# A change to a kernel

A Trainium2 kernel in raw Bass for eight cores. Each change is traced through the code before it is run; then its result is given, and at the end why.

## The inputs

From the reference program:

~~~python
kernel_name = 'mk_metaformer_d1_conv_nhwc512_r4_8652d1'
~~~

The reference program's inputs, by name, type and shape, before any split over the cores:

~~~text
x: float32 [32, 56, 56, 128]
L0_conv_w1: float32 [1, 1, 128, 64]
L0_conv_g1: float32 [64]
L0_conv_b1: float32 [64]
L0_conv_m1: float32 [64]
L0_conv_v1: float32 [64]
L0_conv_w2: float32 [3, 3, 2, 64]
L0_conv_g2: float32 [64]
L0_conv_b2: float32 [64]
L0_conv_m2: float32 [64]
L0_conv_v2: float32 [64]
L0_conv_w3: float32 [1, 1, 64, 128]
L0_conv_g3: float32 [128]
L0_conv_b3: float32 [128]
L0_conv_m3: float32 [128]
L0_conv_v3: float32 [128]
L0_ffn_Wa: float32 [3, 40, 40]
L0_ffn_ba: float32 [3, 40]
L0_ffn_Ws: float32 [3, 40, 40]
L0_ffn_bs: float32 [3, 40]
~~~

## The kernel

This version passes the check below. Parts that the changes do not touch are left out, as marked.

~~~python
from contextlib import ExitStack
import numpy as np
import concourse.bass as bass
from concourse import mybir
F32 = mybir.dt.float32
BF16 = mybir.dt.bfloat16
ALU = mybir.AluOpType
ACT = mybir.ActivationFunctionType
AX_X = mybir.AxisListType.X
P = 128
CORES = 8
BATCH_ALL, HEIGHT, WIDTH, C = 32, 56, 56, 128
BATCH = BATCH_ALL // CORES
CM = 64
HALF = CM // 2
PAIRS = BATCH // 2
NJ, NQ = 7, 8
NPAIR = (NJ + 1) // 2
NK, NO = 4, 2
RING = HEIGHT // (NK * NO)
GROUPS = PAIRS * RING
NT = NJ * P
NH = NT // NO
WPAD = 2
WROW = NJ * NQ * 2
WSLOT = WPAD + WROW
WLEN = RING * NK * WSLOT + 2 * WPAD
WIN_ROWS = (1, 2, 0, 3)
GE = 40
UNITS = 3
U0 = GE + 1
U1 = GE + 2
FW = 32
FB = UNITS * FW
NB = 3
NOUT = 6
H1_COL = (0, 3 * P, 2 * P)
YROWS = 32
YSTEP = 11
NIBBLE = 16
BN_EPS = 0.001
LN1_EPS, LN2_EPS = 1e-6, 1e-5
ROUND = float(2 ** 23)
BIG = float(2 ** 100)
F_NIB, F_HI, F_MID, F_LO, F_ONE, F_OFF = 0, 9, 15, 19, 21, 24
BEHIND = 5
ACT_TILES, ACT_FIRST, FIRST = 3, 2, 5
LAST_FREE = 3
FIRST_TILES = 4
WARM = 8
KEEP_WARM = 5
STEPS = GROUPS + 12
FILLED, FEATURED, DRAINS, LAST_ROWS, LAST_CONV = 6, 9, 14, 17, 19
N_VAR = 1
N_LN = N_VAR + 4
N_RS = 3
N_FEAT = 17
F_READ = 5
N_PICK = 2
N_POST = 8
K_ID, K_W16, K_IOTA, K_EPS, K_NHALF, K_PART = 0, 128, 176, 192, 206, 207
K_END = K_PART + 3
E_BN = K_END
E_W1 = E_BN + 4 * 4
EARLY = E_W1 + CM
L_V2 = 0
L_W3 = L_V2 + 2 * 3 * 2 * HALF
L_L0 = L_W3 + C
L_L1 = L_L0 + 2 * 2 * U0
L_L2 = L_L1 + 2 * UNITS * U1
LATE = L_L2 + (2 * NB - 1) * YROWS
def build(nc, x, early, late, out):
    ctx = ExitStack()
    with ctx:
        def sb(name, shape, dt=F32):
            return ctx.enter_context(nc.sbuf_tensor(name, shape, dt))
        def sem(name):
            return ctx.enter_context(nc.semaphore(name))
        early_sb = sb("early_sb", [P, EARLY])
        late_sb = sb("late_sb", [P, LATE])
        kc = early_sb[:, 0:K_END]
        bn_sb = early_sb[:, E_BN:E_W1].rearrange("p (n s) -> p n s", s=4)
        w1_sb = early_sb[:, E_W1:EARLY]
        v2_sb = late_sb[:, L_V2:L_W3].rearrange("p (h d m) -> p h d m", h=2, d=3)
        w3_raw = late_sb[:, L_W3:L_L0]
        l0_raw = late_sb[0:FB, L_L0:L_L1]
        l1_sb = late_sb[0:UNITS * U0, L_L1:L_L2].rearrange("p (s n) -> p s n", s=2)
        l2_sb = late_sb[0:UNITS * U1, L_L2:LATE].rearrange("p (b n) -> p b n", n=YROWS)
# ... lines 89 to 99 left out
        ident = kc[:, K_ID:K_ID + P]
        first_hit = kc[:, K_W16:K_W16 + 3 * NIBBLE]
        iota1 = kc[:, K_IOTA:K_IOTA + NIBBLE]
        eps = kc[:, K_EPS:K_EPS + 2 * NJ]
        neg_half = kc[:, K_NHALF:K_NHALF + 1]
# ... lines 105 to 123 left out
        flags = sb("flags", [P, NJ, 64], BF16)
        hits = sb("hits", [P, NJ, 3 * NIBBLE], BF16)
        first_bf = sb("first_bf", [P, 3 * NIBBLE], BF16)
        best = sb("best", [P, NJ, 3])
        some = sb("some", [P, NJ, 3])
# ... lines 129 to 133 left out
        yt_sb = sb("yt_sb", [NB * YROWS, P])
        both = sb("both", [P, 2, NJ, 3, 2])
        ysel = sb("ysel", [P, 2, NJ, 3])
        yclip = sb("yclip", [P, 2, NJ, 3])
        active = sb("active", [P, 2, NJ])
        yround = sb("yround", [P, 2, NJ, 2])
        target = sb("target", [P, 2, NJ, 2])
        hot = sb("hot", [P, 2, NJ, 2, NIBBLE])
        pt = ctx.enter_context(nc.psum_tensor("pt", [P, 1024], F32))
        p3 = ctx.enter_context(nc.psum_tensor("p3", [P, 1024], F32))
        p1 = ctx.enter_context(nc.psum_tensor("p1", [P, 512], F32))
        p2 = ctx.enter_context(nc.psum_tensor("p2", [P, 512], F32))
        ph0 = ctx.enter_context(nc.psum_tensor("ph0", [P, 512], F32))
        pm = ctx.enter_context(nc.psum_tensor("pm", [P, 512], F32))
        pyt = p1[0:NB * YROWS, 0:P]
        py = pt[:, NT:NT + NB * YROWS]
# ... lines 150 to 185 left out
        z_act_ready = sem("z_act_ready")
        pick_steps = sem("pick_steps")
        post_steps = [sem(f"post_steps{n}") for n in range(2)]
        BN3_DIAG = 3
        CONV3_SETUP = BN3_DIAG + 1 + 2 * NO
        N_SETUP = CONV3_SETUP + 9 + UNITS + 2
        N_BN = 5
        N_CLEARED = 7
        BN_SCALE1, BN_SCALE2, BN_SCALE3 = 0, 2, 3
        def at(g, count, stage, *part):
            if 0 <= g < count:
                stage(g, *part)
        def act_tiles(g):
            return ACT_FIRST if 1 <= g < FIRST else ACT_TILES
        def feature_rows(g):
            return (p2 if g >= GROUPS - LAST_FREE else ph0)[0:FB, 0:NB * P // 2].bitcast(BF16)
        def layer0_bank(g, c):
            if c == 2 and g == GROUPS - 1:
                return p3[:, 0:512]
            return p3[:, 512:1024] if c == 1 and g >= GROUPS - LAST_FREE else ph0
        def layer1_rows(g, c):
            if g == GROUPS - 1:
                bank, first, n = ((p2, 2 * P, 2 * P), (pm, 2 * P, 2 * P), (ph0, 0, P))[c]
            else:
                bank, first, n = ((p1, 0, 2 * P), (pm, 2 * P, 2 * P), (pm, P, P))[c]
            return bank[0:UNITS * U1, first:first + n]
        with nc.Block() as block:
            @block.sync
            def _(sp):
                def load(g):
                    pair, v = divmod(g, RING)
                    if g >= RING:
                        sp.wait_ge(x1_steps, 2 * (g - RING + 1))
                    if g == 0:
                        sp.dma_start(x_sb[:, v, 0:FIRST_TILES].rearrange("p j c -> p (j c)"), x[g, :, 0:C * FIRST_TILES]).then_inc(x_begun, 16)
                        sp.dma_start(x_sb[:, v, FIRST_TILES:NJ].rearrange("p j c -> p (j c)"), x[g, :, C * FIRST_TILES:NT]).then_inc(x_loaded[v], 16)
                        return
                    if g == 1:
                        sp.wait_ge(x_begun, 16)
                    elif g < 5:
                        sp.wait_ge(x_loaded[g - 2], 16)
                    if g == 4:
                        sp.dma_start(late_sb[:], late).then_inc(late_loaded, 16)
                    sp.dma_start(x_sb[:, v].rearrange("p j c -> p (j c)"), x[g]).then_inc(x_loaded[v], 16)
                def copy_rows(g):
                    pair, v = divmod(g, RING)
                    sp.wait_ge(win_ready, 2 * g + 2)
                    k = NK * v
                    n = NK - 1 if v == RING - 1 else NK
                    sp.dma_start(win[CM:CM + HALF, :, WSLOT * (k + 1):WSLOT * (k + 1 + n)],
                                 win[HALF:CM, :, WSLOT * k:WSLOT * (k + n)]).then_inc(rows_copied[v], 16)
                    n = 1 if v == 0 else 0
                    sp.dma_start(win[CM + HALF:P, :, WSLOT * (k - 1 + n):WSLOT * (k + NK - 1)],
                                 win[0:HALF, :, WSLOT * (k + n):WSLOT * (k + NK)]).then_inc(rows_copied[v], 16)
                def store(g):
                    pair, v = divmod(g, RING)
                    sp.wait_ge(post_steps[g % 2], N_POST * (g // 2 + 1))
                    sp.dma_start(out[g], o_sb[:, v].rearrange("p j c -> p (j c)")).then_inc(out_stored[v], 16)
                for step in range(STEPS):
                    if step < FILLED:
                        at(step, GROUPS, load)
                        at(step - 4, GROUPS, copy_rows)
                    elif step < DRAINS:
                        at(step - 4, GROUPS, copy_rows)
                        at(step, GROUPS, load)
                        at(step - 11, GROUPS, store)
                    else:
                        at(step - 4, GROUPS, copy_rows)
                        at(step - 11, GROUPS, store)
                for v in range(RING):
                    sp.wait_ge(out_stored[v], 16 * PAIRS)
            @block.tensor
            def _(pe):
                def warm_up(_):
                    for n in range(WARM):
                        nc.tensor.matmul(pm[:].rearrange("p (n c) -> p n c", c=P), ones[:], ones[:, None, :].to_broadcast([P, 4, P]),
                                         start=True, stop=True)
                def keep_warm(_):
                    nc.tensor.matmul(pm[:, 0:2 * P].rearrange("p (n c) -> p n c", c=P), ones[:], ones[:, None, :].to_broadcast([P, 2, P]),
                                     start=True, stop=True)
                pe.wait_ge(rings_cleared, 1)
                warm_up(0)
                pe.wait_ge(early_loaded, 16)
                def spread_conv3(_):
                    pe.wait_ge(setup_steps, BN3_DIAG)
                    nc.tensor.matmul(p3[:, 0:2 * C], ones[:], diag[:], start=True, stop=True).then_inc(bn3_psum, 1)
                def transpose(g):
                    v = g % RING
                    pe.wait_ge(z_ready, g + 1)
                    pe.wait_ge(z_act_ready, g + 1)
                    if g >= 1:
                        pe.wait_ge(zt_ready, g)
                    shown = g - 8
                    if shown >= 0:
                        pe.wait_ge(pick_steps, N_PICK * shown + 1)
                    for j in range(NJ):
                        last = nc.tensor.transpose(pt[:, P * j:P * j + P], z_sb[:, v, j], ident)
                    last.then_inc(zt_psum, 1)
                def conv1(g):
# ... lines 285 to 288 left out
                    if g >= 6:
                        pe.wait_ge(h1_ready, 2 * (g - 6) + 1)
                    shown = min(g - 7, GROUPS - 1)
                    if shown >= 0:
                        pe.wait_ge(yt_ready, shown + 1)
# ... lines 294 to 322 left out
                def conv3(g):
                    v = g % RING
                    pe.wait_ge(h2_ready, 2 * (g + 1))
                    if g == 0:
                        pe.wait_ge(setup_steps, CONV3_SETUP)
                    if g >= 1:
                        pe.wait_ge(x1_steps, 2 * g - 1)
                    for j in range(NJ):
                        for o in range(NO):
                            last = nc.tensor.matmul(p3[CM * o:CM * o + CM, P * j:P * j + P], h2_sb[:, j, o], w3_sb[:, o],
                                                    start=True, stop=True)
                    last.then_inc(c3_psum, 1)
# ... lines 335 to 347 left out
                def cols(c):
                    return (0, 2 * P) if c < 2 else (2 * P, P)
# ... lines 350 to 365 left out
                def layer1(g, c):
                    if c == 0 and 1 <= g < GROUPS - 1:
                        pe.wait_ge(yt_ready, g)
                    if c == (2 if g == GROUPS - 1 else 1) and g >= 1:
                        pe.wait_ge(h1_ready, 2 * g)
                    pe.wait_ge(h0_ready, 3 * g + c + 1)
                    lo, n = cols(c)
                    for p in range(2):
                        last = nc.tensor.matmul(layer1_rows(g, c), l1_sb[:, p], h0_sb[:, c, n * p:n * p + n],
                                                start=(p == 0), stop=(p == 1))
                    last.then_inc(h1_psum, 1)
# ... lines 377 to 402 left out
                def outputs(g):
                    v = g % RING
                    pe.wait_ge(yt_ready, g + 1)
                    if g >= 1:
                        pe.wait_ge(pick_steps, N_PICK * (g - 1) + 1)
                    t = min(g + 7, GROUPS - 1)
                    if t >= 0:
                        pe.wait_ge(zt_ready, t + 1)
                    nc.tensor.transpose(py, yt_sb[:], ident[0:NB * YROWS, 0:NB * YROWS]).then_inc(y_psum, 1)
                for step in range(STEPS):
# ... lines 413 to 455 left out
                    elif step == LAST_CONV:
# ... lines 457 to 465 left out
                        at(step - 8, GROUPS, layer1, 1)
                    elif step == LAST_CONV + 1:
                        at(step - 8, GROUPS, layer0, 0)
                        at(step - 8, GROUPS, layer0, 1)
# ... lines 470 to 474 left out
                        at(step - 8, GROUPS, layer1, 1)
                    elif step == LAST_CONV + 2:
                        at(step - 8, GROUPS, features)
                        at(step - 9, GROUPS, layer1, 2)
# ... lines 479 to 485 left out
                        at(step - 8, GROUPS, layer1, 1)
                    elif step == LAST_CONV + 3:
                        layer2_last(0)
                        layer2_last(1)
                        at(step - 9, GROUPS, outputs)
            @block.scalar
            def _(act):
# ... lines 493 to 495 left out
                def zt_out(g):
                    v = g % RING
                    act.wait_ge(zt_psum, g + 1)
                    if g >= RING:
                        act.wait_ge(c1_psum, g - RING + 1)
                    nc.scalar.copy(zt_sb[:, v].rearrange("p j t -> p (j t)"), pt[:, 0:NT]).then_inc(zt_ready, 1)
# ... lines 502 to 515 left out
                def h2_out(g):
                    v = g % RING
                    act.wait_ge(c2_psum, g + 1)
                    if g >= 1:
                        act.wait_ge(c3_psum, g)
                    for o in range(NO):
                        rows = slice(CM * o, CM * o + CM)
                        nc.scalar.activation(h2_sb[rows, :, o].rearrange("p j (a k) -> p j a k", k=NK),
                                             p2[rows, 0:NH].rearrange("p (k j a) -> p j a k", k=NK, j=NJ), ACT.Relu,
                                             scale=bn_scale[rows, BN_SCALE2:BN_SCALE2 + 1],
                                             bias=bn_bias[rows, BN_SCALE2:BN_SCALE2 + 1]).then_inc(h2_ready, 1)
                def normalise_act(g, part):
                    v = g % RING
                    if part == 0:
                        act.wait_ge(rs_steps, N_RS * (g + 1))
                        if g >= RING:
                            act.wait_ge(x1_steps, 2 * (g - RING + 1))
                    for j in range(act_tiles(g) - 1) if part == 0 else range(act_tiles(g) - 1, act_tiles(g)):
                        last = nc.scalar.activation(z_sb[:, v, j], x_sb[:, v, j], ACT.Identity,
                                                    scale=rs_sb[:, v, 0, j:j + 1], bias=rs_sb[:, v, 1, j:j + 1])
                    if part == 1:
                        last.then_inc(z_act_ready, 1)
                def ft_out(g):
                    v = g % RING
                    act.wait_ge(ft_psum, g + 1)
                    if g >= 2:
                        act.wait_ge(h0_psum, 3 * (g - 1))
                    nc.scalar.copy(ft_sb[:, g % 2], feature_rows(g)).then_inc(ft_ready, 1)
                def h0_out(g, c):
                    v = g % RING
                    n = 4 * P if c < 2 else 2 * P
                    act.wait_ge(h0_psum, 3 * g + c + 1)
                    if g >= 1:
                        act.wait_ge(h1_psum, 3 * (g - 1) + c + 1)
                    nc.scalar.activation(h0_sb[:, c, 0:n], layer0_bank(g, c)[0:UNITS * U0, 0:n], ACT.Relu).then_inc(h0_ready, 1)
                def h1_out(g, part):
                    if g == GROUPS - 1:
                        bank, first, lo, n = ((p2, 2 * P, 0, 2 * P), (ph0, 0, 2 * P, P), (pm, 2 * P, 3 * P, 2 * P))[part]
                        act.wait_ge(h1_psum, 3 * g + part + 1)
                    else:
                        bank, first, lo, n = ((p1, 0, 0, 2 * P), (pm, P, 2 * P, 3 * P))[part]
                        act.wait_ge(h1_psum, 3 * g + (1, 3)[part])
                    if g >= 1:
                        act.wait_ge(yt_psum, g)
                    nc.scalar.activation(h1_sb[:, lo:lo + n], bank[0:UNITS * U1, first:first + n], ACT.Relu).then_inc(h1_ready, 1)
                def yt_out(g):
                    v = g % RING
                    act.wait_ge(yt_psum, g + 1)
                    if g >= 1:
                        act.wait_ge(y_psum, g)
                    nc.scalar.copy(yt_sb[:], pyt).then_inc(yt_ready, 1)
                def roots(n):
                    w = n % RING
                    act.wait_ge(ln_steps, N_LN * n + N_VAR)
                    nc.scalar.activation(std[:], veps[:, w], ACT.Sqrt).then_inc(std_ready, 1)
                for step in range(STEPS):
# ... lines 572 to 582 left out
                    elif step < LAST_ROWS:
# ... lines 584 to 598 left out
                        if step < LAST_ROWS - 1:
                            at(step - 8, GROUPS, h1_out, 1)
                    elif step < LAST_CONV:
                        at(step - 8, GROUPS, ft_out)
                        at(step - 5, GROUPS, h2_out)
# ... lines 604 to 609 left out
                        at(step - 8, GROUPS, h0_out, 2)
                    elif step == LAST_CONV:
                        at(step - 8, GROUPS, ft_out)
                        at(step - 9, GROUPS, h1_out, 1)
# ... lines 614 to 618 left out
                        at(step - 7, GROUPS, ft_out)
                    elif step == LAST_CONV + 1:
                        at(step - 2, GROUPS + BEHIND, roots)
                        at(step - 8, GROUPS, h0_out, 0)
# ... lines 623 to 626 left out
                        at(step - 8, GROUPS, h0_out, 2)
                    elif step == LAST_CONV + 2:
                        at(step - 8, GROUPS, ft_out)
                        at(step - 9, GROUPS, h1_out, 1)
# ... lines 631 to 636 left out
                        at(step - 8, GROUPS, h1_out, 2)
                    elif step == LAST_CONV + 3:
                        at(step - 9, GROUPS, yt_out)
            @block.gpsimd
            def _(pool):
                nc.gpsimd.memset(ones[:], 1.0).then_inc(rings_cleared, 1)
                pads = win[:, :, WSLOT:-WSLOT - 2 * WPAD].rearrange("p h (k a) -> p h k a", a=WSLOT)[:, :, :, 0:WPAD]
                nc.gpsimd.memset(pads, 0.0).then_inc(rings_cleared, 1)
                nc.gpsimd.memset(win[:, :, 0:WSLOT], 0.0).then_inc(rings_cleared, 1)
                nc.gpsimd.memset(win[:, :, -WSLOT - 2 * WPAD:], 0.0).then_inc(rings_cleared, 1)
                nc.gpsimd.memset(feat[:], 0.0).then_inc(rings_cleared, 1)
                nc.gpsimd.memset(h2_sb[:], 0.0).then_inc(rings_cleared, 1)
                nc.gpsimd.memset(l0_sb[:], 0.0).then_inc(rings_cleared, 1)
                pool.wait_ge(early_loaded, 16)
                gain, shift, mean, var = (bn_sb[:, n] for n in range(4))
                nc.gpsimd.tensor_scalar(bn_tmp[:], var, 1.0, BN_EPS, ALU.mult, ALU.add).then_inc(bn_folded, 1)
                pool.wait_ge(bn_folded, 1)
                nc.gpsimd.tensor_tensor(bn_bias[:], bn_tmp[:], neg_half.to_broadcast([P, 4]), ALU.pow).then_inc(bn_folded, 1)
                pool.wait_ge(bn_folded, 2)
                nc.gpsimd.tensor_tensor(bn_scale[:], bn_bias[:], gain, ALU.mult).then_inc(bn_folded, 1)
                pool.wait_ge(bn_folded, 3)
                nc.gpsimd.tensor_tensor(bn_tmp[:], bn_scale[:], mean, ALU.mult).then_inc(bn_folded, 1)
                pool.wait_ge(bn_folded, 4)
                nc.gpsimd.tensor_tensor(bn_bias[:], shift, bn_tmp[:], ALU.subtract).then_inc(bn_folded, 1)
                def scales(n):
                    w = n % RING
                    pool.wait_ge(ln_steps, N_LN * (n + 1))
                    nc.gpsimd.tensor_scalar(rs_sb[:, w, 3].rearrange("p (n j) -> p n j", n=2), stats[:, w, :, 0:NJ, 1], -1.0, 1.0,
                                            ALU.mult, ALU.mult).then_inc(rs_steps, 1)
                    nc.gpsimd.tensor_scalar(rs_sb[:, w, 2], rs_sb[:, w, 0], 1.0, 1.0, ALU.mult, ALU.add).then_inc(rs_steps, 1)
                    pool.wait_ge(rs_steps, N_RS * n + 1)
                    nc.gpsimd.tensor_tensor(rs_sb[:, w, 1], rs_sb[:, w, 0], rs_sb[:, w, 3], ALU.mult).then_inc(rs_steps, 1)
                def base_pool(g, part):
                    v = g % RING
                    w = (v + BEHIND) % RING
                    if part == 0:
                        pool.wait_ge(rs_steps, N_RS * (g + BEHIND + 1))
                        pool.wait_ge(feat_steps, N_FEAT * g + F_READ)
                    half = NJ // 2
                    for j in range(half) if part == 0 else range(half, NJ):
                        last = nc.gpsimd.tensor_scalar(o_sb[:, v, j], o_sb[:, v, j], rs_sb[:, w, 2, NJ + j:NJ + j + 1],
                                                       rs_sb[:, w, 1, NJ + j:NJ + j + 1], ALU.mult, ALU.add)
                    if part == 1:
                        last.then_inc(base_ready, 1)
                def normalise(g):
                    v = g % RING
                    pool.wait_ge(rs_steps, N_RS * (g + 1))
                    if g >= RING:
                        pool.wait_ge(x1_steps, 2 * (g - RING + 1))
                    pool.nop(nofuse=True)
                    for j in range(act_tiles(g), NJ):
                        last = nc.gpsimd.tensor_scalar(z_sb[:, v, j], x_sb[:, v, j], rs_sb[:, v, 0, j:j + 1],
                                                       rs_sb[:, v, 1, j:j + 1], ALU.mult, ALU.add)
                    last.then_inc(z_ready, 1)
                for step in range(STEPS):
                    if step < FILLED:
                        at(step, GROUPS + BEHIND, scales)
                        at(step, GROUPS, normalise)
                    elif step < DRAINS:
                        at(step - 8, GROUPS, base_pool, 1)
                        at(step, GROUPS + BEHIND, scales)
                        at(step, GROUPS, normalise)
                        at(step - 7, GROUPS, base_pool, 0)
                    elif step == DRAINS:
                        at(step - 8, GROUPS, base_pool, 1)
                        at(step, GROUPS + BEHIND, scales)
                        at(step - 7, GROUPS, base_pool, 0)
                        at(step - 7, GROUPS, base_pool, 1)
                    else:
                        at(step, GROUPS + BEHIND, scales)
                        if step < DRAINS + 3:
                            for part in range(2):
                                base_pool(2 * step - 22, part)
                            for part in range(2):
                                base_pool(2 * step - 21, part)
                        else:
                            at(step - 5, GROUPS, base_pool, 0)
                            at(step - 5, GROUPS, base_pool, 1)
            @block.vector
            def _(dve):
                nc.vector.memset(warm[:], 1.0).then_inc(warm_ready, 1)
                nc.vector.memset(stats[:], 0.0).then_inc(setup_steps, 1)
                dve.wait_ge(setup_steps, 1)
                def fold_conv3(_):
                    dve.wait_ge(bn_folded, N_BN)
                    nc.vector.tensor_scalar(diag[:, 0:C], ident, bn_scale[:, BN_SCALE3:BN_SCALE3 + 1], None, ALU.mult).then_inc(setup_steps, 1)
                    nc.vector.tensor_scalar(diag[:, C:2 * C], ident, bn_bias[:, BN_SCALE3:BN_SCALE3 + 1], None, ALU.mult).then_inc(setup_steps, 1)
                def split_conv3(_):
                    k = BN3_DIAG
                    dve.wait_ge(late_loaded, 16)
                    dve.wait_ge(rings_cleared, N_CLEARED)
                    dve.wait_ge(bn3_psum, 1)
                    nc.vector.tensor_tensor(w3_sb[:], w3_raw[:, None, :].to_broadcast([P, NO, C]),
                                            p3[:, None, 0:C].to_broadcast([P, NO, C]), ALU.mult).then_inc(setup_steps, 1)
                    dve.wait_ge(setup_steps, k + 1)
                    for o in range(NO):
                        row = CM * (1 - o)
                        nc.vector.tensor_copy(w3_sb[row:row + 1, o], p3[row:row + 1, C:2 * C]).then_inc(setup_steps, 1)
                        nc.vector.memset(h2_sb[row:row + 1, :, o], 1.0).then_inc(setup_steps, 1)
                def split_layer0(_):
                    k = CONV3_SETUP
                    nc.vector.tensor_copy(ident_bf[:], ident).then_inc(setup_steps, 1)
                    nc.vector.tensor_copy(first_bf[:], first_hit).then_inc(setup_steps, 1)
                    dve.wait_ge(rings_cleared, N_CLEARED)
                    ones_cols = feat[:].rearrange("p v (t f) -> p v t f", f=FW)[:, :, 0:NJ, F_ONE:F_ONE + 3]
# ... lines 742 to 747 left out
                    dve.wait_ge(setup_steps, k + 4)
                    nc.vector.tensor_tensor(wide[:], src, part[:, 0], ALU.subtract).then_inc(setup_steps, 1)
                    dve.wait_ge(setup_steps, k + 5)
                    nc.vector.tensor_copy(part[:, 1], wide[:]).then_inc(setup_steps, 1)
                    dve.wait_ge(setup_steps, k + 6)
                    nc.vector.tensor_tensor(part[:, 2], wide[:], part[:, 1], ALU.subtract).then_inc(setup_steps, 1)
                    dve.wait_ge(setup_steps, k + 7)
                    nc.vector.tensor_scalar(wide[:], part[:, 0], pick[0], None, ALU.mult).then_inc(setup_steps, 1)
                    dve.wait_ge(setup_steps, k + 8)
                    nc.vector.scalar_tensor_tensor(wide[:], part[:, 1], pick[1], wide[:], ALU.mult, ALU.add).then_inc(setup_steps, 1)
                    dve.wait_ge(setup_steps, k + 9)
                    to = [(FW * t, l0_sb[FW * t:FW * t + FW, 0:2, :, U0 * t:U0 * t + U0].rearrange("p a s n -> p (a s) n"), 0, 4) for t in range(UNITS)]
                    to += [(0, l0_sb[0:FW, 2, :, U0 * a:U0 * a + U0], 2 * a, 2) for a in range(2)]
                    for row, dst, first, n in to:
                        rows, cols = slice(row, row + FW), slice(U0 * first, U0 * (first + n))
                        nc.vector.scalar_tensor_tensor(dst, part[rows, 2, cols].rearrange("p (s n) -> p s n", n=U0), pick[2][rows],
                                                       wide[rows, cols].rearrange("p (s n) -> p s n", n=U0),
                                                       ALU.mult, ALU.add).then_inc(setup_steps, 1)
                def pair_of(tiles, i):
                    if 2 * i + 1 < NJ:
                        return tiles[:, 2 * i:2 * i + 2].rearrange("p t c -> p c t")
                    return tiles[:, 2 * i, :, None].to_broadcast([P, C, 2])
                def stats1(g, i):
                    pair, v = divmod(g, RING)
                    if g == 0 and i == 0:
                        dve.wait_ge(x_begun, 16)
                    if i == (FIRST_TILES // 2 if g == 0 else 0):
                        dve.wait_ge(x_loaded[v], 16 * (pair + 1))
                    last = nc.vector.bn_stats(stats[:, v, 0, 2 * i:2 * i + 2].rearrange("p t s -> p (t s)"), pair_of(x_sb[:, v], i))
                    if i == NPAIR - 1:
                        last.then_inc(stats1_taken, 1)
                def stats2(g, i):
                    v = g % RING
                    if i == 0:
                        dve.wait_ge(x1_steps, 2 * (g + 1))
                    last = nc.vector.bn_stats(stats[:, (v + BEHIND) % RING, 1, 2 * i:2 * i + 2].rearrange("p t s -> p (t s)"),
                                              pair_of(o_sb[:, v], i))
                    if i == NPAIR - 1:
                        last.then_inc(stats2_taken, 1)
                def moments(n):
                    w = n % RING
                    if n == 0:
                        dve.wait_ge(early_loaded, 16)
                    dve.wait_ge(stats1_taken, min(n, GROUPS - 1) + 1)
                    if n >= BEHIND:
                        dve.wait_ge(stats2_taken, n - BEHIND + 1)
                    if n >= RING:
                        dve.wait_ge(z_ready, n - RING + 1)
                        dve.wait_ge(z_act_ready, n - RING + 1)
                    nc.vector.scalar_tensor_tensor(veps[:, w].rearrange("p (n j) -> p n j", n=2), stats[:, w, :, 0:NJ, 2], 1.0 / C,
                                                   eps.rearrange("p (n j) -> p n j", n=2), ALU.mult, ALU.add).then_inc(ln_steps, 1)
                def inverse(n, part):
                    w = n % RING
# ... lines 801 to 810 left out
                    else:
                        dve.wait_ge(ln_steps, k + 3)
                        old = n - RING - BEHIND
                        if old >= 0:
                            dve.wait_ge(base_ready, old + 1)
                        nc.vector.scalar_tensor_tensor(rs_sb[:, w, 0], near_one[:], 1.5, inv[:], ALU.add, ALU.mult).then_inc(ln_steps, 1)
                def residual(g, part):
                    pair, v = divmod(g, RING)
                    z = z_sb[:, v].rearrange("p j c -> p (j c)")
                    if part == 0:
                        dve.wait_ge(c3_psum, g + 1)
                        nc.vector.tensor_tensor(z, p3[:, 0:NT], z, ALU.add).then_inc(x1_steps, 1)
                    else:
                        dve.wait_ge(x1_steps, 2 * g + 1)
                        if g >= RING:
                            dve.wait_ge(out_stored[v], 16 * pair)
                        nc.vector.scalar_tensor_tensor(o_sb[:, v].rearrange("p j c -> p (j c)"), z, 0.0, x_sb[:, v].rearrange("p j c -> p (j c)"),
                                                       ALU.max, ALU.add).then_inc(x1_steps, 1)
                def features(g, part):
                    v = g % RING
# ... lines 831 to 834 left out
                    def spread(ap, n):
                        return ap[:, :, :, None].to_broadcast([P, NJ, ap.shape[2], n])
                    def each(ap, n):
                        return ap[:, :, None].to_broadcast([P, NJ, n])
                    if part == 0:
                        dve.wait_ge(ln_steps, N_LN * (g + BEHIND + 1))
                        nc.vector.tensor_tensor(tvar[:], veps[:, w, NJ:], rs_sb[:, w, 0, NJ:], ALU.mult).then_inc(feat_steps, 1)
                        nc.vector.scalar_tensor_tensor(cen[:], each(stats[:, w, 1, 0:NJ, 1], 2), -1.0, o_sb[:, v, :, 45:47], ALU.mult, ALU.add).then_inc(feat_steps, 1)
                    elif part == 1:
                        dve.wait_ge(feat_steps, k + 1)
                        nc.vector.scalar_tensor_tensor(thr[:], tvar[:], 0.5, stats[:, w, 1, 0:NJ, 1], ALU.mult, ALU.add).then_inc(feat_steps, 1)
                        dve.wait_ge(feat_steps, k + 2)
                        nc.vector.tensor_tensor(yv[:], cen[:], each(rs_sb[:, w, 0, NJ:], 2), ALU.mult).then_inc(feat_steps, 1)
# ... lines 848 to 855 left out
                    elif part == 3:
                        if g == 0:
                            dve.wait_ge(setup_steps, N_SETUP)
                        dve.wait_ge(feat_steps, k + 5)
                        nc.vector.tensor_tensor(hits[:], flags[:, :, NIBBLE:64], first_bf[:, None, :].to_broadcast([P, NJ, 3 * NIBBLE]),
                                                ALU.mult).then_inc(feat_steps, 1)
                        dve.wait_ge(feat_steps, k + 6)
                        nc.vector.tensor_tensor(rest[:], yv[:], f[:, :, F_HI:F_MID:3], ALU.subtract).then_inc(feat_steps, 1)
                        if g >= RING:
                            dve.wait_ge(pick_steps, N_PICK * (g - RING + 1))
                        nc.vector.tensor_tensor(m[:, :, 0], flags[:, :, 0], flags[:, :, 1], ALU.mult).then_inc(feat_steps, 1)
                    elif part == 4:
                        dve.wait_ge(feat_steps, k + 7)
                        nc.vector.tensor_reduce(best[:], hits[:].rearrange("p t (a n) -> p t a n", n=NIBBLE), AX_X, ALU.min).then_inc(feat_steps, 1)
                        dve.wait_ge(feat_steps, k + 8)
                        nc.vector.tensor_copy(f[:, :, F_MID:F_LO].rearrange("p t (a n) -> p t a n", n=2), spread(rest[:], 2)).then_inc(feat_steps, 1)
                        dve.wait_ge(feat_steps, k + 9)
                        nc.vector.tensor_tensor(notadd[:], flags[:, :, 0], m[:, :, 0], ALU.subtract).then_inc(feat_steps, 1)
                    elif part == 5:
                        dve.wait_ge(feat_steps, k + 10)
                        nc.vector.tensor_scalar(some[:], best[:], 0.0, None, ALU.is_lt).then_inc(feat_steps, 1)
                        dve.wait_ge(feat_steps, k + 11)
                        nc.vector.tensor_tensor(f[:, :, F_LO:F_ONE], rest[:], f[:, :, F_MID:F_LO:2], ALU.subtract).then_inc(feat_steps, 1)
                        dve.wait_ge(feat_steps, k + 12)
                        nc.vector.tensor_tensor(m[:, :, 1], notadd[:], flags[:, :, 2], ALU.mult).then_inc(feat_steps, 1)
                    else:
                        dve.wait_ge(feat_steps, k + 13)
                        nc.vector.scalar_tensor_tensor(f[:, :, F_NIB:F_HI].rearrange("p t (a n) -> p t a n", n=3), spread(best[:], 3), float(NIBBLE),
                                                       spread(some[:], 3), ALU.add, ALU.mult).then_inc(feat_steps, 1)
                        dve.wait_ge(feat_steps, k + 15)
                        nc.vector.tensor_scalar(f[:, :, F_OFF:F_OFF + 2], m, -1.0, 1.0, ALU.mult, ALU.add).then_inc(feat_steps, 1)
                def post(g, part):
                    v = g % RING
                    k = N_POST * (g // 2)
                    done = post_steps[g % 2]
                    m = picks[:, v]
                    chosen, on = both[:, g % 2], active[:, g % 2]
                    if part == 0:
                        dve.wait_ge(y_psum, g + 1)
                        nc.vector.tensor_tensor(chosen, py[:, 0:NJ * YSTEP].rearrange("p (t n) -> p t n", n=YSTEP)[:, :, 0:NOUT].rearrange("p t (a s) -> p t a s", s=2),
                                                      m[:, :, None, :].to_broadcast([P, NJ, 3, 2]), ALU.mult).then_inc(pick_steps, 1)
                        nc.vector.tensor_tensor(on, m[:, :, 0], m[:, :, 1], ALU.add).then_inc(pick_steps, 1)
                    elif part == 1:
                        dve.wait_ge(pick_steps, N_PICK * (g + 1))
                        nc.vector.tensor_tensor(ysel[:, g % 2], chosen[:, :, :, 0], chosen[:, :, :, 1], ALU.add).then_inc(done, 1)
                    elif part == 2:
                        dve.wait_ge(done, k + 1)
                        nc.vector.tensor_scalar(yclip[:, g % 2], ysel[:, g % 2], 0.0, float(NIBBLE - 1), ALU.max, ALU.min).then_inc(done, 1)
                    elif part == 3:
                        dve.wait_ge(done, k + 2)
                        nc.vector.tensor_scalar(yround[:, g % 2], yclip[:, g % 2, :, 0:2], ROUND, ROUND, ALU.add, ALU.subtract).then_inc(done, 1)
                    elif part == 4:
                        dve.wait_ge(done, k + 3)
                        nc.vector.scalar_tensor_tensor(target[:, g % 2], yround[:, g % 2], 1.0, on[:, :, None].to_broadcast([P, NJ, 2]),
                                                             ALU.add, ALU.mult).then_inc(done, 1)
                    elif part == 5:
                        dve.wait_ge(done, k + 4)
                        nc.vector.tensor_tensor(hot[:, g % 2], iota1[:, None, None, :].to_broadcast([P, NJ, 2, NIBBLE]),
                                                      target[:, g % 2, :, :, None].to_broadcast([P, NJ, 2, NIBBLE]), ALU.is_equal).then_inc(done, 1)
                    elif part in (6, 7):
                        n, lo = ((0, 32), (1, 36))[part - 6]
                        dve.wait_ge(done, k + part - 1)
                        if part == 6:
                            dve.wait_ge(base_ready, g + 1)
                        o = o_sb[:, v, :, lo:lo + NIBBLE]
                        nc.vector.scalar_tensor_tensor(o, hot[:, g % 2, :, n], 2.0, o, ALU.mult, ALU.add).then_inc(done, 1)
                    else:
                        dve.wait_ge(done, k + 7)
                        o = o_sb[:, v, :, 40]
                        nc.vector.scalar_tensor_tensor(o, yclip[:, g % 2, :, 2], 0.5, o, ALU.is_gt, ALU.add).then_inc(done, 1)
                for step in range(STEPS):
                    if step < FILLED:
# ... lines 928 to 937 left out
                    elif step < FEATURED:
# ... lines 939 to 975 left out
                        at(step - 8, GROUPS, features, 2)
                    elif step < LAST_CONV + 1:
                        at(step - 9, GROUPS, features, 3)
                        at(step - 3, GROUPS + BEHIND, inverse, 0)
# ... lines 980 to 1005 left out
                        at(step - 8, GROUPS, features, 0)
                        at(step - 8, GROUPS, features, 1)
                        at(step - 8, GROUPS, features, 2)
                    elif step == LAST_CONV + 1:
                        at(step - 9, GROUPS, features, 3)
                        at(step - 3, GROUPS + BEHIND, inverse, 0)
                        at(step - 9, GROUPS, features, 4)
                        at(step - 3, GROUPS + BEHIND, inverse, 1)
                        at(step - 9, GROUPS, features, 5)
                        at(step - 3, GROUPS + BEHIND, inverse, 2)
                        at(step - 9, GROUPS, features, 6)
                        at(step - 3, GROUPS + BEHIND, inverse, 3)
                        at(step - 7, GROUPS, residual, 0)
                        at(step - 11, GROUPS, post, 0)
                        at(step - 8, GROUPS, features, 0)
                        at(step - 8, GROUPS, features, 1)
                        at(step - 8, GROUPS, features, 2)
                        at(step - 8, GROUPS, features, 3)
                        at(step - 8, GROUPS, features, 4)
                        at(step - 8, GROUPS, features, 5)
                        at(step - 8, GROUPS, features, 6)
                        at(step - 7, GROUPS, residual, 1)
                        at(step - 7, GROUPS, stats2, 0)
                        at(step - 7, GROUPS, stats2, 1)
                        at(step - 7, GROUPS, stats2, 2)
                        at(step - 7, GROUPS, stats2, 3)
                        at(step - 2, GROUPS + BEHIND, moments)
                        at(step - 12, GROUPS, post, 5)
                        at(step - 12, GROUPS, post, 6)
                        at(step - 12, GROUPS, post, 7)
                    elif step == LAST_CONV + 2:
                        at(step - 3, GROUPS + BEHIND, inverse, 0)
                        at(step - 13, GROUPS, post, 8)
                        at(step - 3, GROUPS + BEHIND, inverse, 1)
                        at(step - 12, GROUPS, post, 1)
                        at(step - 3, GROUPS + BEHIND, inverse, 2)
                        at(step - 12, GROUPS, post, 2)
                        at(step - 3, GROUPS + BEHIND, inverse, 3)
                        at(step - 11, GROUPS, post, 0)
                        at(step - 8, GROUPS, features, 0)
                        at(step - 8, GROUPS, features, 1)
                        at(step - 8, GROUPS, features, 2)
                        at(step - 8, GROUPS, features, 3)
                        at(step - 8, GROUPS, features, 4)
                        at(step - 8, GROUPS, features, 5)
                        at(step - 8, GROUPS, features, 6)
                        at(step - 12, GROUPS, post, 3)
                        at(step - 11, GROUPS, post, 1)
                        at(step - 12, GROUPS, post, 4)
                        at(step - 11, GROUPS, post, 2)
                        at(step - 12, GROUPS, post, 5)
                        at(step - 11, GROUPS, post, 3)
                        at(step - 12, GROUPS, post, 6)
                        at(step - 11, GROUPS, post, 4)
                        at(step - 12, GROUPS, post, 7)
                        at(step - 11, GROUPS, post, 5)
                        at(step - 12, GROUPS, post, 8)
                        at(step - 11, GROUPS, post, 6)
                    elif step == LAST_CONV + 3:
                        at(step - 12, GROUPS, post, 7)
                        at(step - 11, GROUPS, post, 0)
                        at(step - 12, GROUPS, post, 8)
                        at(step - 11, GROUPS, post, 1)
                        at(step - 11, GROUPS, post, 2)
                        at(step - 11, GROUPS, post, 3)
                        at(step - 11, GROUPS, post, 4)
                        at(step - 11, GROUPS, post, 5)
                        at(step - 11, GROUPS, post, 6)
                        at(step - 11, GROUPS, post, 7)
                        at(step - 11, GROUPS, post, 8)
                    else:
                        at(step - 11, GROUPS, post, 0)
                        at(step - 11, GROUPS, post, 1)
                        at(step - 11, GROUPS, post, 2)
                        at(step - 11, GROUPS, post, 3)
                        at(step - 11, GROUPS, post, 4)
                        at(step - 11, GROUPS, post, 5)
                        at(step - 11, GROUPS, post, 6)
                        at(step - 11, GROUPS, post, 7)
                        at(step - 11, GROUPS, post, 8)
def _constants():
    k = np.zeros((P, K_END), np.float32)
    k[:, K_ID:K_ID + P] = np.eye(P)
    k[:, K_W16:K_W16 + 48] = np.tile(np.arange(-16, 0), 3)
    k[:, K_IOTA:K_IOTA + 16] = np.arange(1, 17)
    k[:, K_EPS:K_EPS + NJ] = LN1_EPS
    k[:, K_EPS + NJ:K_EPS + 2 * NJ] = LN2_EPS
    k[:, K_NHALF] = -0.5
    for row, part in _feature_parts():
        for t in range(UNITS):
            k[FW * t + row, K_PART + part] = 1.0
    return k
def _feature_parts():
    rows = [(F_NIB + 3 * a + n, n) for a in range(3) for n in range(3)]
    rows += [(F_HI + 3 * a + n, n) for a in range(2) for n in range(3)]
    rows += [(F_MID + 2 * a + n, n) for a in range(2) for n in range(2)]
    rows += [(F_LO + a, 0) for a in range(2)]
    rows += [(F_ONE + n, n) for n in range(3)]
    rows += [(F_OFF + a, 0) for a in range(2)]
    return rows
def _layer0(W, b):
    out = np.zeros((2, 2, FW, U0), np.float32)
    for pos in range(2):
        for p in range(2):
# ... lines 1110 to 1121 left out
            o[F_OFF + p, GE] = -1.0
    return out
def _place(inputs):
    f = {n.replace("L0_conv_", "").replace("L0_ffn_", ""): np.asarray(a) for n, a in inputs.items()}
    W, bias = (f["Wa"], f["Ws"]), (f["ba"], f["bs"])
    bn = np.zeros((P, 4, 4), np.float32)
    for n, part in enumerate("gbmv"):
        p1, p2, p3 = f[part + "1"], f[part + "2"], f[part + "3"]
        bn[:, n, 0] = np.tile(p1[:HALF], 4)
        bn[:, n, 1] = np.tile(p1[HALF:], 4)
        bn[:, n, 2] = np.tile(p2, 2)
# ... lines 1133 to 1141 left out
    l0 = np.tile(_layer0(W, bias).transpose(2, 0, 1, 3), (UNITS, 1, 1, 1))
# ... lines 1143 to 1149 left out
        def head(t, m, row, which):
            l2[t, :GE, m, row] = W[p][2][which]
            l2[t, GE + p, m, row] = bias[p][2][which]
# ... lines 1153 to 1166 left out
    for first, part in ((0, _constants()), (E_BN, bn), (E_W1, f["w1"].reshape(C, CM))):
        early[:, first:first + part.size // P] = part.reshape(P, -1)
    w3 = np.tile(f["w3"].reshape(CM, C), (NO, 1))
    for first, rows, part in ((L_V2, P, v2), (L_W3, P, w3), (L_L0, FB, l0), (L_L1, UNITS * U0, l1), (L_L2, UNITS * U1, l2)):
        late[:rows, first:first + part.size // rows] = part.reshape(rows, -1)
    return {"early": early, "late": late}
IMAGE_DIMS = (PAIRS, 2, RING, NK, NO, NJ, NQ, C)
GROUP_ORDER = (0, 2, 4, 6, 1, 3, 5, 7)
def _to_groups(images):
    return np.ascontiguousarray(images.reshape(IMAGE_DIMS).transpose(GROUP_ORDER)).reshape(GROUPS, P, NT)
def _from_groups(groups):
    dims = [IMAGE_DIMS[d] for d in GROUP_ORDER]
    return groups.reshape(dims).transpose(np.argsort(GROUP_ORDER)).reshape(BATCH, HEIGHT, WIDTH, C)
def kernel(**inputs):
    import concourse.bacc as bacc
    from concourse.bass_utils import run_bass_kernel_spmd as run
    nc = bacc.Bacc("TRN2", target_bir_lowering=False, num_devices=CORES)
    weights = {f"{n}_dram": a for n, a in _place({n: a for n, a in inputs.items() if n != "x"}).items()}
    x = np.asarray(inputs["x"]).reshape(CORES, BATCH, HEIGHT, WIDTH, C)
    per_core = [{"x_dram": _to_groups(x[core]), **weights} for core in range(CORES)]
    args = [nc.dram_tensor(n, a.shape, mybir.dt.from_np(a.dtype), kind="ExternalInput").ap() for n, a in per_core[0].items()]
    args.append(nc.dram_tensor("out_dram", (GROUPS, P, NT), F32, kind="ExternalOutput").ap())
    build(nc, *args)
    results = run(nc, per_core, core_ids=list(range(CORES))).results
    return np.concatenate([_from_groups(r["out_dram"]) for r in results], axis=0)
~~~

## The check

Each version is built for the chip and then run in the instruction-level simulator with its race detector on. The run must end, and the outputs must be finite and agree with the reference within bounds. A version can fail by a data race, a semaphore race, a deadlock, NaN or inf, wrong values, a read of memory that it has not written, or a refusal by the build. The simulator fills memory that was never written with NaN and refuses most reads of bytes that still belong to an earlier tile. The race detector takes semaphore waits and drains, with what follows from them, as order. Queue order serves between TensorE's matmuls and transposes, except in the row-tile case below; on another engine it does not order a compute instruction's write after an earlier compute instruction's read, whatever the distance. It also counts as data races, when nothing orders them, two engines on one PSUM bank and 32-partition quadrant, reads included; two matmuls from different row tiles of one tiling mode into one bank and quadrant; and two Pool instructions in which different Q7 cores both read or both write the same 16 partitions, the cores being counted from each operand's start partition. A wait on an engine's compute instruction covers its earlier compute instructions. Most reads of SBUF or PSUM bytes last written under another tensor's name are refused, padding included.

## Change 1, to the kernel above

~~~diff
--- before.py
+++ after.py
@@ -58,6 +58,7 @@
 F_READ = 5
 N_PICK = 2
 N_POST = 8
+POOL_POSTS = (6, 7, 8, 9)
 K_ID, K_W16, K_IOTA, K_EPS, K_NHALF, K_PART = 0, 128, 176, 192, 206, 207
 K_END = K_PART + 3
 E_BN = K_END
@@ -688,6 +689,19 @@
                         last = nc.gpsimd.tensor_scalar(z_sb[:, v, j], x_sb[:, v, j], rs_sb[:, v, 0, j:j + 1],
                                                        rs_sb[:, v, 1, j:j + 1], ALU.mult, ALU.add)
                     last.then_inc(z_ready, 1)
+                def post(g):
+                    v = g % RING
+                    k = N_POST * (g // 2)
+                    done = post_steps[g % 2]
+                    chosen, on = both[:, g % 2], active[:, g % 2]
+                    pool.wait_ge(pick_steps, N_PICK * (g + 1))
+                    nc.gpsimd.tensor_tensor(ysel[:, g % 2], chosen[:, :, :, 0], chosen[:, :, :, 1], ALU.add).then_inc(done, 1)
+                    pool.wait_ge(done, k + 1)
+                    nc.gpsimd.tensor_scalar(yclip[:, g % 2], ysel[:, g % 2], 0.0, float(NIBBLE - 1), ALU.max, ALU.min).then_inc(done, 1)
+                    pool.wait_ge(done, k + 2)
+                    nc.gpsimd.tensor_scalar(yround[:, g % 2], yclip[:, g % 2, :, 0:2], ROUND, ROUND - 1.0, ALU.add, ALU.subtract).then_inc(done, 1)
+                    pool.wait_ge(done, k + 3)
+                    nc.gpsimd.tensor_tensor(target[:, g % 2], yround[:, g % 2], on[:, :, None].to_broadcast([P, NJ, 2]), ALU.mult).then_inc(done, 1)
                 for step in range(STEPS):
                     if step < FILLED:
                         at(step, GROUPS + BEHIND, scales)
@@ -702,16 +716,27 @@
                         at(step, GROUPS + BEHIND, scales)
                         at(step - 7, GROUPS, base_pool, 0)
                         at(step - 7, GROUPS, base_pool, 1)
+                        post(6)
+                    elif step == DRAINS + 1:
+                        at(step, GROUPS + BEHIND, scales)
+                        for part in range(2):
+                            base_pool(8, part)
+                        post(7)
+                        for part in range(2):
+                            base_pool(9, part)
+                    elif step == DRAINS + 2:
+                        at(step, GROUPS + BEHIND, scales)
+                        for part in range(2):
+                            base_pool(10, part)
+                        post(8)
+                        for part in range(2):
+                            base_pool(11, part)
                     else:
                         at(step, GROUPS + BEHIND, scales)
-                        if step < DRAINS + 3:
-                            for part in range(2):
-                                base_pool(2 * step - 22, part)
-                            for part in range(2):
-                                base_pool(2 * step - 21, part)
-                        else:
-                            at(step - 5, GROUPS, base_pool, 0)
-                            at(step - 5, GROUPS, base_pool, 1)
+                        if step == DRAINS + 3:
+                            post(9)
+                        at(step - 5, GROUPS, base_pool, 0)
+                        at(step - 5, GROUPS, base_pool, 1)
             @block.vector
             def _(dve):
                 nc.vector.memset(warm[:], 1.0).then_inc(warm_ready, 1)
@@ -890,8 +915,12 @@
                     done = post_steps[g % 2]
                     m = picks[:, v]
                     chosen, on = both[:, g % 2], active[:, g % 2]
+                    if g in POOL_POSTS and 0 < part < 5:
+                        return
                     if part == 0:
                         dve.wait_ge(y_psum, g + 1)
+                        if g - 2 in POOL_POSTS:
+                            dve.wait_ge(done, k)
                         nc.vector.tensor_tensor(chosen, py[:, 0:NJ * YSTEP].rearrange("p (t n) -> p t n", n=YSTEP)[:, :, 0:NOUT].rearrange("p t (a s) -> p t a s", s=2),
                                                       m[:, :, None, :].to_broadcast([P, NJ, 3, 2]), ALU.mult).then_inc(pick_steps, 1)
                         nc.vector.tensor_tensor(on, m[:, :, 0], m[:, :, 1], ALU.add).then_inc(pick_steps, 1)
@@ -1030,18 +1059,16 @@
                         at(step - 7, GROUPS, stats2, 2)
                         at(step - 7, GROUPS, stats2, 3)
                         at(step - 2, GROUPS + BEHIND, moments)
-                        at(step - 12, GROUPS, post, 5)
-                        at(step - 12, GROUPS, post, 6)
-                        at(step - 12, GROUPS, post, 7)
                     elif step == LAST_CONV + 2:
+                        at(step - 11, GROUPS, post, 0)
+                        at(step - 11, GROUPS, post, 1)
+                        at(step - 11, GROUPS, post, 2)
                         at(step - 3, GROUPS + BEHIND, inverse, 0)
-                        at(step - 13, GROUPS, post, 8)
+                        at(step - 11, GROUPS, post, 3)
                         at(step - 3, GROUPS + BEHIND, inverse, 1)
-                        at(step - 12, GROUPS, post, 1)
+                        at(step - 11, GROUPS, post, 4)
                         at(step - 3, GROUPS + BEHIND, inverse, 2)
-                        at(step - 12, GROUPS, post, 2)
                         at(step - 3, GROUPS + BEHIND, inverse, 3)
-                        at(step - 11, GROUPS, post, 0)
                         at(step - 8, GROUPS, features, 0)
                         at(step - 8, GROUPS, features, 1)
                         at(step - 8, GROUPS, features, 2)
@@ -1049,26 +1076,6 @@
                         at(step - 8, GROUPS, features, 4)
                         at(step - 8, GROUPS, features, 5)
                         at(step - 8, GROUPS, features, 6)
-                        at(step - 12, GROUPS, post, 3)
-                        at(step - 11, GROUPS, post, 1)
-                        at(step - 12, GROUPS, post, 4)
-                        at(step - 11, GROUPS, post, 2)
-                        at(step - 12, GROUPS, post, 5)
-                        at(step - 11, GROUPS, post, 3)
-                        at(step - 12, GROUPS, post, 6)
-                        at(step - 11, GROUPS, post, 4)
-                        at(step - 12, GROUPS, post, 7)
-                        at(step - 11, GROUPS, post, 5)
-                        at(step - 12, GROUPS, post, 8)
-                        at(step - 11, GROUPS, post, 6)
-                    elif step == LAST_CONV + 3:
-                        at(step - 12, GROUPS, post, 7)
-                        at(step - 11, GROUPS, post, 0)
-                        at(step - 12, GROUPS, post, 8)
-                        at(step - 11, GROUPS, post, 1)
-                        at(step - 11, GROUPS, post, 2)
-                        at(step - 11, GROUPS, post, 3)
-                        at(step - 11, GROUPS, post, 4)
                         at(step - 11, GROUPS, post, 5)
                         at(step - 11, GROUPS, post, 6)
                         at(step - 11, GROUPS, post, 7)
~~~

### Trace

1. The hunks in diff order:
 - Constant `POOL_POSTS = (6, 7, 8, 9)`.
 - A Pool `post(g)`: four instructions on `both`, `active`, `ysel`, `yclip`, `yround`, `target`. It waits on `pick_steps` and on `post_steps[g % 2]`, and increments the latter four times.
 - Pool step loop: calls `post(6)` to `post(9)` at steps 14 to 17 and unrolls the `base_pool` calls.
 - Vector `post`: parts 1 to 4 return at once for groups 6 to 9. Part 0 gains `dve.wait_ge(done, k)` when `g - 2` is in `POOL_POSTS`.
 - Vector step 20 (`LAST_CONV + 1`): three `post` calls removed.
 - Vector step 21: `post` calls reordered and several removed. The step 22 block goes, so its tail now ends step 21.

2. Constants. BATCH = 4, PAIRS = 2, RING = 56 / 8 = 7, GROUPS = 14, STEPS = 26, DRAINS = 14, LAST_CONV = 19, N_POST = 8.

3. Pool `base_pool` coverage. The old steps 15 and 16 ran groups `2 * step - 22` and `2 * step - 21`: 8, 9 and 10, 11. The new literals are 8, 9, 10, 11. Step 17 runs `post(9)` and then group 12, and step 18 runs group 13. Each group still runs once, in order.

4. Pool arithmetic. `yround` is now (x + 2^23) - (2^23 - 1). 2^23 - 1 is exact in fp32, so this gives round(x) + 1. `target` multiplies that by `on`, which matches the old (yround + 1) * on. The operands are SBUF tensors over 128 partitions with no PSUM, so the Trainium skill's PSUM rule that GpSimd cannot touch it is kept.

5. Does Pool read its own results early? Each of its last three instructions waits on `done` at k + 1, k + 2, k + 3, and each increment is attached to the producing instruction. The page "GPSIMD Engine Reference" says that Q7 cores are not ordered against each other by program order and that a wait on the producer's semaphore is needed where a Pool instruction reads partitions that a different core wrote in the preceding one; here the waits are present in any case.

6. First Pool trip, `post(6)`: k = 8 * 3 = 24, and `pick_steps` must reach 2 * 7 = 14, which the two part-0 instructions of vector `post(6, 0)` bring about. Pool then takes `post_steps[0]` from 24 to 28 if group 4 has finished its eight. Vector part 5 waits `done >= k + 4 - 0`, that is 28, and parts 6, 7, 8 wait 29, 30, 31. Four Pool increments and four vector ones make eight, so the semaphore arithmetic fits the split, provided that vector parts 5 to 8 are still called.

7. Does Pool's long wait in `post(6)` block something that vector needs before `post(6, 0)` at step 17? At Pool step 14, `base_pool(6)` and `base_pool(7)` come before it, so `base_ready` is 8. Vector `post(g, 6)` waits `base_ready >= g + 1`, which is 7 for group 6. `inverse` part 3 waits for `old = n - 12`; at step 20 n = 17 gives old = 5, so 6 suffices. No cycle shows on these lines; part of `inverse` is left out.

8. Part 0 overwrites `both[:, g % 2]` and `active[:, g % 2]`, which Pool's group g - 2 reads. `if g - 2 in POOL_POSTS: dve.wait_ge(done, k)` with k = N_POST * (g // 2) requires all eight increments of every earlier group of that parity, Pool's among them. That orders the overwrite. The same wait makes the counting strict: for g = 10, k = 40 on `post_steps[0]`; for g = 11, k = 40 on `post_steps[1]`.

9. So who calls parts 5 to 8 of groups 8 and 9? In the old code:
 - Step 20: `at(step - 12, GROUPS, post, 5)`, 6 and 7 are group 8. Step 21: `at(step - 13, GROUPS, post, 8)` is group 8's last part.
 - Step 21: `at(step - 12, GROUPS, post, 1)` through part 8 are group 9.
 The diff removes every one of these lines. What it adds in step 21 is `at(step - 11, GROUPS, post, 0)` to part 4, group 10. The calls kept after `features` are `step - 11` parts 5 to 8, again group 10.

10. Could other places supply them?
 - Step 20, fully printed, keeps only `at(step - 11, GROUPS, post, 0)`, group 9 part 0.
 - Step 22 now falls to `else`, with `step - 11` = 11; step 23 gives 12, step 24 gives 13.
 - Pool `post` has four instructions and stops at `target`.
 - Lines 980 to 1005 for steps up to 19 are left out, but no hunk touches them. The hunk headers bear this out: offset 25 before the part-0 hunk, 29 at line 1030, 27 at line 1049, with nothing added in between.
 - A copy of group 8's parts 5 to 8 in those lines would have run twice in the passing version, adding `2.0 * hot` twice into `o`. So there was no such copy, and group 9 cannot have run there ahead of its part 0 at step 20.

11. Count `post_steps[0]`. Groups 0, 2, 4, 6 give at most 32. Group 8 gives four from Pool, hence 36. The next vector instruction on it is `post(10, 0)`, first in step 21: `g - 2` = 8 is in `POOL_POSTS`, so it executes `dve.wait_ge(done, 40)`. Only group 10 and later could raise the value past 36, and all of those stand behind this wait on the same queue: parts 1 to 8 of group 10 are vector's, and group 12 is at step 23. The wait is never met.

12. The rest follows. SyncE `store(8)` waits `post_steps[0] >= 8 * 5` = 40 and stops too, so the last `out_stored` waits fail. `post_steps[1]` is similar: groups 1, 3, 5, 7 give 32, group 9 gives 4, so `store(9)` and `post(11, 0)` would want 40 and see 36.

13. Anything met earlier? On the printed lines, Pool's `post(6)` to `post(9)` are ordered by `pick_steps` before them and `done` after them. Whether `post(8, 0)` at step 19 comes after `post(6, 8)` depends on left-out lines; the opposite order would also be a hang. No fresh memory is read: each new Pool operand is written by part 0 or by Pool itself.

14. Weighing. The arithmetic, coverage of `base_pool` and buffer ordering hold. The dropped vector calls for parts 5 to 8 of groups 8 and 9 leave a wait for 40 against a value of 36 on every schedule. The forecast is a deadlock, with vector stuck at `post(10, 0)`.

Verdict before the run: it deadlocks (chance of passing: 3 in 100).

### Result

The version deadlocked.

~~~text
DeadlockException: Deadlock detected!
simulate(): machine quiescent with 17 timeline(s) still parked — deadlock:
  core 0 I-1325: parked on SemWait { wait: SyncWait { sync_type: semaphore, id: 155, ant_name: Some("pick_steps"), wait_mode: sem_ge_imm, wait_value: Some(21), wait_reg: None }, receive_overhead_ns: 12 }
  core 0 I-138: parked on SemWait { wait: SyncWait { sync_type: semaphore, id: 156, ant_name: Some("post_steps0"), wait_mode: sem_ge_imm, wait_value: Some(40), wait_reg: None }, receive_overhead_ns: 0 }
  core 0 I-1888: parked on SemWait { wait: SyncWait { sync_type: semaphore, id: 144, ant_name: Some("ft_psum"), wait_mode: sem_ge_imm, wait_value: Some(14), wait_reg: None }, receive_overhead_ns: 4 }
  core 0 I-2271: parked on SemWait { wait: SyncWait { sync_type: semaphore, id: 131, ant_name: Some("ln_steps"), wait_mode: sem_ge_imm, wait_value: Some(95), wait_reg: None }, receive_overhead_ns: 35 }
  core 0 I-3342: parked on SemWait { wait: SyncWait { sync_type: semaphore, id: 156, ant_name: Some("post_steps0"), wait_mode: sem_ge_imm, wait_value: Some(40), wait_reg: None }, receive_overhead_ns: 7 }
[cut]
~~~

## Trying a fix

Steps 9 to 11 found it. Of the two `post_steps0` waits for 40, one is `post(10, 0)` and one `store(8)`; the count stops at 36. `pick_steps` 21 is `outputs(11)`, `ln_steps` 95 is `scales(18)`, both behind Vector. The printed message is cut.

~~~diff
--- before.py
+++ after.py
@@ -1060,5 +1060,13 @@
                         at(step - 7, GROUPS, stats2, 3)
                         at(step - 2, GROUPS + BEHIND, moments)
+                        at(step - 12, GROUPS, post, 5)
+                        at(step - 12, GROUPS, post, 6)
+                        at(step - 12, GROUPS, post, 7)
+                        at(step - 12, GROUPS, post, 8)
                     elif step == LAST_CONV + 2:
+                        at(step - 12, GROUPS, post, 5)
+                        at(step - 12, GROUPS, post, 6)
+                        at(step - 12, GROUPS, post, 7)
+                        at(step - 12, GROUPS, post, 8)
                         at(step - 11, GROUPS, post, 0)
                         at(step - 11, GROUPS, post, 1)
~~~

Step 20 finishes group 8 and step 21 finishes group 9, so each parity reaches 40 before `post(10, 0)` and `post(11, 0)`. Pool, parked in `scales(18)`, has already run `post(8)`, `post(9)` and the bases they need, so parts 5 to 8 cannot wait in a circle. The remaining risk is a later race or a count in left-out lines that the deadlock hid. The printed orders hold, so a pass is expected. Chance of passing: 88 in 100.

The patched version passed the check.

The run confirms that the eight restored calls clear the deadlock and that no second fault that the check can see lay behind it; the patched version was not run on a chip. The patch cures the fault and keeps the split with Pool. Group 9's four calls need only precede `post(11, 0)`; standing before `post(10, 0)`, they make it wait for Pool's `post(9)` too. By the printed orders, a place after `features` part 6 in step 21 would also serve.

## Why change 1 failed

The rule is in the code: a `wait_ge` can be met only by increments that do not themselves depend on its passing. Before the change Vector called parts 1 to 8 of groups 8 and 9, so each of them added eight counts. Without the new wait in part 0 the dropped calls would still have left counts short: `store(8)` needs 40, and part 2 of group 10 needs 41. A chip would hang too, since the Trainium skill's "Debugging Trainium Hangs" names unsatisfiable semaphore waits as a cause (not run).

The trace in hindsight. The forecast was right, and steps 9 and 11 decided it. Step 10 had to exclude lines 980 to 1005, which are left out, and did so from the hunk offsets 25, 29 and 27 and from the passing version's behaviour. Step 13 left open whether `post(8, 0)` precedes `post(6, 8)`: the run got past a wait for 32, since the printed waits on `post_steps0` are for 40, so that order was sound. The second shortage, in step 12, 36 on `post_steps[1]`, was not reached in the printed part of the message; the patched version lacks it, as it also restores group 9's calls, though no run tested those alone.

To carry over. When a change splits one group's stages between two engines and rewrites an unrolled tail schedule, list for each group every stage call that remains and total its increments before each wait on that semaphore. A removed call with a different step offset belongs to a different group than the calls of the same stage left beside it.
